# How the residual tile kept for the expert stage is produced on GpSimd, and the waits around its two source buffers

A Trainium2 kernel in raw Bass, reviewed for correctness before it was run.

## The reference

~~~python
import numpy as np
import jax
import jax.numpy as jnp
def _softmax(x, axis=-1):
    return jax.nn.softmax(x, axis=axis)
def _gelu(x):
    return jax.nn.gelu(x, approximate=True)
def _silu(x):
    return jax.nn.silu(x)
def _sigmoid(x):
    return jax.nn.sigmoid(x)
def _layernorm(x, axis=-1, eps=1e-05):
    m = jnp.mean(x, axis=axis, keepdims=True)
    v = jnp.var(x, axis=axis, keepdims=True)
    return (x - m) / jnp.sqrt(v + eps)
def _scatter_add(tgt, idx, src, axis=0):
    return tgt.at[idx].add(src)
def _segment_sum(src, seg, n):
    return jax.ops.segment_sum(src, seg, n)
kernel_name = 'mk_vit_tower_cls_d1_tok_img256_r4_590122'
def setup_inputs(seed: int=0):
    np.random.seed(seed)
    _w = jnp.asarray
    def _rec_inputs():
        import jax
        import jax.numpy as jnp
        _rk = jax.random.key(seed)
        x = -0.000202321 + 1.00025 * jax.random.normal(jax.random.fold_in(_rk, 1), (16, 64, 56, 56), jnp.float32)
        cls_tok = 0.02 * jax.random.normal(jax.random.fold_in(_rk, 5), (1, 1, 64), jnp.float32)
        return (x, cls_tok)
    x, cls_tok = _rec_inputs()
    def _L0_tok_setup():
        import jax, jax.numpy as jnp
        import numpy as np
        B, C, H, W = (8, 64, 56, 56)
        K = 3
        def _unfold3x3(x):
            b, c, h, w = x.shape
            xp = jnp.pad(x, ((0, 0), (0, 0), (1, 1), (1, 1)))
            patches = jnp.stack([xp[:, :, i:i + h, j:j + w] for i in range(K) for j in range(K)], axis=2)
            return patches.reshape(b, c * K * K, h * w).transpose(0, 2, 1)
        key = jax.random.key(seed)
        ks = jax.random.split(key, 8)
        d = C * K * K
        s1 = 1.0 / np.sqrt(d)
        s2 = 1.0 / np.sqrt(C)
        return {'x': jax.random.normal(ks[0], (B, C, H, W), jnp.float32), 'W1': jax.random.uniform(ks[1], (d, C), jnp.float32, -s1, s1), 'b1': jax.random.uniform(ks[2], (C,), jnp.float32, -s1, s1), 'W2': jax.random.uniform(ks[3], (C, d), jnp.float32, -s2, s2), 'b2': jax.random.uniform(ks[4], (d,), jnp.float32, -s2, s2), 'W3': jax.random.uniform(ks[5], (d, C), jnp.float32, -s1, s1), 'b3': jax.random.uniform(ks[6], (C,), jnp.float32, -s1, s1)}
    _L0_tok_all = _L0_tok_setup()
    _L0_tok_in = {k: v for k, v in _L0_tok_all.items() if k in ('W1', 'b1', 'W2', 'b2', 'W3', 'b3')}
    del _L0_tok_all
    def _L0_attn_setup():
        import jax, jax.numpy as jnp
        import numpy as np
        EPS_NORM = 1e-06
        EPS_ATTN = 1e-06
        HEADS = 8
        def rmsnorm(x, w):
            ms = jnp.mean(x * x, axis=-1, keepdims=True)
            return w * (x * jax.lax.rsqrt(ms + EPS_NORM))
        def linear_attention(x, w_qkv, w_out, b_out):
            B, N, D = x.shape
            hd = D // HEADS
            qkv = (x @ w_qkv).reshape(B, N, 3, HEADS, hd)
            q, k, v = (qkv[:, :, 0], qkv[:, :, 1], qkv[:, :, 2])
            q = jax.nn.elu(q) + 1.0
            k = jax.nn.elu(k) + 1.0
            kv = jnp.einsum('bnhd,bnhm->bhdm', k, v)
            z = 1.0 / (jnp.einsum('bnhd,bhd->bnh', q, k.sum(axis=1)) + EPS_ATTN)
            out = jnp.einsum('bnhd,bhdm,bnh->bnhm', q, kv, z)
            out = out.reshape(B, N, D)
            return out @ w_out + b_out
        key = jax.random.key(seed)
        ks = jax.random.split(key, 4)
        B, N, D = (16, 2048, 64)
        x = jax.random.normal(ks[0], (B, N, D), dtype=jnp.float32)
        w_norm1 = jnp.ones((D,), dtype=jnp.float32)
        w_qkv = jax.random.normal(ks[1], (D, 3 * D), dtype=jnp.float32) * 0.02
        w_out = jax.random.normal(ks[2], (D, D), dtype=jnp.float32) * 0.02
        b_out = jnp.zeros((D,), dtype=jnp.float32)
        w_norm2 = jnp.ones((D,), dtype=jnp.float32)
        return {'x': x, 'w_norm1': w_norm1, 'w_qkv': w_qkv, 'w_out': w_out, 'b_out': b_out, 'w_norm2': w_norm2}
    _L0_attn_all = _L0_attn_setup()
    _L0_attn_in = {k: v for k, v in _L0_attn_all.items() if k in ('w_norm1', 'w_qkv', 'w_out', 'b_out', 'w_norm2')}
    del _L0_attn_all
    def _L0_ffn_setup():
        import jax, jax.numpy as jnp
        import numpy as np
        E, D, H, TOP_K = (6, 64, 64, 2)
        ROUTER_H = D // 2
        key = jax.random.key(seed)
        ks = jax.random.split(key, 12)
        s = 1.0 / np.sqrt(D)
        sh = 1.0 / np.sqrt(H)
        sr = 1.0 / np.sqrt(ROUTER_H)
        return {'features': jax.random.normal(ks[0], (8, 1024, D), dtype=jnp.float32), 'router_w1': jax.random.uniform(ks[1], (D, ROUTER_H), jnp.float32, -s, s), 'router_b1': jnp.zeros((ROUTER_H,), jnp.float32), 'router_w2': jax.random.uniform(ks[2], (ROUTER_H, E), jnp.float32, -sr, sr), 'router_b2': jnp.zeros((E,), jnp.float32), 'expert_w1': jax.random.uniform(ks[3], (E, D, H), jnp.float32, -s, s), 'expert_b1': jnp.zeros((E, H), jnp.float32), 'expert_w2': jax.random.uniform(ks[4], (E, H, H), jnp.float32, -sh, sh), 'expert_b2': jnp.zeros((E, H), jnp.float32), 'expert_w3': jax.random.uniform(ks[5], (E, H, D), jnp.float32, -sh, sh), 'expert_b3': jnp.zeros((E, D), jnp.float32)}
    _L0_ffn_all = _L0_ffn_setup()
    _L0_ffn_in = {k: v for k, v in _L0_ffn_all.items() if k in ('router_w1', 'router_b1', 'router_w2', 'router_b2', 'expert_w1', 'expert_b1', 'expert_w2', 'expert_b2', 'expert_w3', 'expert_b3')}
    del _L0_ffn_all
    return {'x': x, 'cls_tok': cls_tok, 'L0_tok_W1': _L0_tok_in['W1'], 'L0_tok_b1': _L0_tok_in['b1'], 'L0_tok_W2': _L0_tok_in['W2'], 'L0_tok_b2': _L0_tok_in['b2'], 'L0_tok_W3': _L0_tok_in['W3'], 'L0_tok_b3': _L0_tok_in['b3'], 'L0_attn_w_norm1': _L0_attn_in['w_norm1'], 'L0_attn_w_qkv': _L0_attn_in['w_qkv'], 'L0_attn_w_out': _L0_attn_in['w_out'], 'L0_attn_b_out': _L0_attn_in['b_out'], 'L0_attn_w_norm2': _L0_attn_in['w_norm2'], 'L0_ffn_router_w1': _L0_ffn_in['router_w1'], 'L0_ffn_router_b1': _L0_ffn_in['router_b1'], 'L0_ffn_router_w2': _L0_ffn_in['router_w2'], 'L0_ffn_router_b2': _L0_ffn_in['router_b2'], 'L0_ffn_expert_w1': _L0_ffn_in['expert_w1'], 'L0_ffn_expert_b1': _L0_ffn_in['expert_b1'], 'L0_ffn_expert_w2': _L0_ffn_in['expert_w2'], 'L0_ffn_expert_b2': _L0_ffn_in['expert_b2'], 'L0_ffn_expert_w3': _L0_ffn_in['expert_w3'], 'L0_ffn_expert_b3': _L0_ffn_in['expert_b3']}
def reference(x, cls_tok, L0_tok_W1, L0_tok_b1, L0_tok_W2, L0_tok_b2, L0_tok_W3, L0_tok_b3, L0_attn_w_norm1, L0_attn_w_qkv, L0_attn_w_out, L0_attn_b_out, L0_attn_w_norm2, L0_ffn_router_w1, L0_ffn_router_b1, L0_ffn_router_w2, L0_ffn_router_b2, L0_ffn_expert_w1, L0_ffn_expert_b1, L0_ffn_expert_w2, L0_ffn_expert_b2, L0_ffn_expert_w3, L0_ffn_expert_b3):
    import jax
    import jax.numpy as jnp
    def _L0_tok_ref(x, W1, b1, W2, b2, W3, b3):
        import jax, jax.numpy as jnp
        import numpy as np
        B, C, H, W = (8, 64, 56, 56)
        K = 3
        def _unfold3x3(x):
            b, c, h, w = x.shape
            xp = jnp.pad(x, ((0, 0), (0, 0), (1, 1), (1, 1)))
            patches = jnp.stack([xp[:, :, i:i + h, j:j + w] for i in range(K) for j in range(K)], axis=2)
            return patches.reshape(b, c * K * K, h * w).transpose(0, 2, 1)
        t = _unfold3x3(x)
        h1 = jax.nn.relu(jnp.einsum('bld,dc->blc', t, W1) + b1)
        s = jax.nn.sigmoid(jnp.einsum('blc,cd->bld', h1, W2) + b2)
        out = jnp.einsum('bld,dc->blc', t * s, W3) + b3
        return out
    def _L0_attn_ref(x, w_norm1, w_qkv, w_out, b_out, w_norm2):
        import jax, jax.numpy as jnp
        import numpy as np
        EPS_NORM = 1e-06
        EPS_ATTN = 1e-06
        HEADS = 8
        def rmsnorm(x, w):
            ms = jnp.mean(x * x, axis=-1, keepdims=True)
            return w * (x * jax.lax.rsqrt(ms + EPS_NORM))
        def linear_attention(x, w_qkv, w_out, b_out):
            B, N, D = x.shape
            hd = D // HEADS
            qkv = (x @ w_qkv).reshape(B, N, 3, HEADS, hd)
            q, k, v = (qkv[:, :, 0], qkv[:, :, 1], qkv[:, :, 2])
            q = jax.nn.elu(q) + 1.0
            k = jax.nn.elu(k) + 1.0
            kv = jnp.einsum('bnhd,bnhm->bhdm', k, v)
            z = 1.0 / (jnp.einsum('bnhd,bhd->bnh', q, k.sum(axis=1)) + EPS_ATTN)
            out = jnp.einsum('bnhd,bhdm,bnh->bnhm', q, kv, z)
            out = out.reshape(B, N, D)
            return out @ w_out + b_out
        h = x + linear_attention(rmsnorm(x, w_norm1), w_qkv, w_out, b_out)
        return h + rmsnorm(h, w_norm2)
    def _L0_ffn_ref(features, router_w1, router_b1, router_w2, router_b2, expert_w1, expert_b1, expert_w2, expert_b2, expert_w3, expert_b3):
        import jax, jax.numpy as jnp
        import numpy as np
        E, D, H, TOP_K = (6, 64, 64, 2)
        ROUTER_H = D // 2
        rh = jax.nn.relu(features @ router_w1 + router_b1)
        expert_logits = jax.nn.softmax(rh @ router_w2 + router_b2, axis=-1)
        top_w, top_i = jax.lax.top_k(expert_logits, TOP_K)
        routing_weights = jax.nn.softmax(top_w, axis=-1)
        h1 = jax.nn.relu(jnp.einsum('bsd,edh->bseh', features, expert_w1) + expert_b1)
        h2 = jax.nn.relu(jnp.einsum('bseh,ehf->bsef', h1, expert_w2) + expert_b2)
        expert_out = jnp.einsum('bsef,efo->bseo', h2, expert_w3) + expert_b3
        sel = jnp.take_along_axis(expert_out, top_i[:, :, :, None], axis=2)
        combined = jnp.sum(sel * routing_weights[..., None], axis=2)
        return combined
    h = _L0_tok_ref(x, L0_tok_W1, L0_tok_b1, L0_tok_W2, L0_tok_b2, L0_tok_W3, L0_tok_b3)
    h = jnp.concatenate([jnp.broadcast_to(cls_tok, (h.shape[0], 1, h.shape[2])), h], axis=1)
    h = h + _L0_attn_ref(_layernorm(h, axis=-1), L0_attn_w_norm1, L0_attn_w_qkv, L0_attn_w_out, L0_attn_b_out, L0_attn_w_norm2)
    h = h + _L0_ffn_ref(_layernorm(h, axis=-1), L0_ffn_router_w1, L0_ffn_router_b1, L0_ffn_router_w2, L0_ffn_router_b2, L0_ffn_expert_w1, L0_ffn_expert_b1, L0_ffn_expert_w2, L0_ffn_expert_b2, L0_ffn_expert_w3, L0_ffn_expert_b3)
    return h
_drawn_inputs = setup_inputs
def setup_inputs(seed=0):
    import zlib
    import numpy as np
    out = dict(_drawn_inputs(seed))
    spreads = {'L0_attn_w_norm1': (1.0, 0.6),
     'L0_attn_b_out': (0.0, 0.1),
     'L0_attn_w_norm2': (1.0, 0.2),
     'L0_ffn_router_b1': (0.0, 0.451),
     'L0_ffn_router_b2': (0.0, 0.3),
     'L0_ffn_expert_b1': (0.0, 0.8),
     'L0_ffn_expert_b2': (0.0, 0.65),
     'L0_ffn_expert_b3': (0.0, 0.287)}
    factors = {'cls_tok': 38.438, 'L0_tok_b1': 8.0, 'L0_attn_w_qkv': 8.0, 'L0_attn_w_out': 8.0}
    for name, (base, spread) in spreads.items():
        noise = np.random.default_rng([zlib.crc32(name.encode()), seed]).standard_normal(out[name].shape)
        drawn = base * np.exp(spread * noise) if base else spread * noise
        out[name] = jnp.asarray(drawn.astype(out[name].dtype))
    for name, factor in factors.items():
        out[name] = (out[name] * factor).astype(out[name].dtype)
    return out
~~~

## The kernel before

This version passed the check below.

Parts that the change does not touch are left out, as marked.

~~~python
from contextlib import ExitStack
import numpy as np
import concourse.bass as bass
from concourse import mybir
F32 = mybir.dt.float32
F32R = mybir.dt.float32r
I32 = mybir.dt.int32
ALU = mybir.AluOpType
ACT = mybir.ActivationFunctionType
AX_X = mybir.AxisListType.X
B, C, H, W = 16, 64, 56, 56
HEADS, HD = 8, 8
E, RH = 6, 32
TOKENS = H * W + 1
P = 128
PW = W + 2
ROWS = 8
CHUNKS = H // ROWS
N = ROWS * W
TILE, NT = 112, 4
PAIRS = B // 2
NCLS = PAIRS
UNITS = 9
XC_LEN = 9 * PW + W
XR_LEN = 7 * PW + W
EPS_LN, EPS_RMS, EPS_ATT = 1e-5, 1e-6, 1e-6
OFFSET_PAIRS = [((0, 0), (0, 1)), ((1, 0), (1, 1)), ((2, 0), (2, 1)), ((0, 2), (1, 2))]
LAST_OFFSET = (2, 2)
# ... lines 29 to 41 left out
COLS, PACK_W = columns()
SPLIT_W = COLS["eb3"][1]
def build(nc, xpad, pack, out):
    ctx = ExitStack()
    with ctx:
        def sb(name, shape, dt=F32):
            return ctx.enter_context(nc.sbuf_tensor(name, shape, dt))
        def sem(name):
            return ctx.enter_context(nc.semaphore(name))
# ... lines 51 to 107 left out
        rx_b = sb("rx_b", [TILE, NT * P])
        sum_b = sb("sum_b", [P, N])
        nrm_b = sb("nrm_b", [P, N])
        h3 = sb("h3", [P, N])
        h3_ffn = sb("h3_ffn", [P, N])
        sq_c = sb("sq_c", [P, N])
        xc_b = sb("xc_b", [P, N])
# ... lines 115 to 120 left out
        G = NT * 2
# ... lines 122 to 136 left out
        ps = ctx.enter_context(nc.psum_tensor("ps", [P, 8, 512], F32))
        S0, S1, L0, L1, M0, F5, F6, F7 = range(8)
        KV = (F7, F5)
# ... lines 140 to 155 left out
        (h1_set, h1lo_set, gated_set, xca_set, var_set, rxa_set, hn_set, u_set, eq1_set, qf_set, ek1_set, kf_set,
         kvsum_set, kvm_set, clsden_set, clsatt_set) = (
            sem(n) for n in ("h1_set", "h1lo_set", "gated_set", "xca_set", "var_set", "rxa_set", "hn_set", "u_set",
                             "eq1_set", "qf_set", "ek1_set", "kf_set", "kvsum_set", "kvm_set", "clsden_set",
                             "clsatt_set"))
        (den_set, zed_set, att_set, h2_set, msb_set, rxb_set, nrm_set, h3_set, xcb_set, varb_set, rxc_set, y_set,
         ylo_set, gate_step, gh_set, res_set) = (
            sem(n) for n in ("den_set", "zed_set", "att_set", "h2_set", "msb_set", "rxb_set", "nrm_set", "h3_set",
                             "xcb_set", "varb_set", "rxc_set", "y_set", "ylo_set", "gate_step", "gh_set",
                             "res_set"))
        rstda_set, rmsb_set, rstdb_set, sumb_set, h3f_set = (
            sem(n) for n in ("rstda_set", "rmsb_set", "rstdb_set", "sumb_set", "h3f_set"))
        GATE_STEPS = 24
        SETUP_DVE = 7
# ... lines 170 to 182 left out
        FULL, CLS = (NT, TILE), (1, NCLS)
        block = ctx.enter_context(nc.Block())
        @block.sync
        def _(sp):
# ... lines 187 to 209 left out
            def load_cur(c, t):
                at, before, stored = reg(c * N), reg(t + 0), reg(48 * t + 48)
                sp.wait_ge(h3_set, before)
                sp.wait_ge(attn_done, before)
                sp.wait_ge(ring_stored, stored)
# ... lines 215 to 217 left out
            def store_ring(c, s, t):
                at, now = reg(c * N), reg(s + 1)
                loaded = None if t is None else reg(48 * t)
                if t is not None:
                    sp.wait_ge(cur_loaded, loaded)
                sp.wait_ge(h_set, now)
# ... lines 224 to 237 left out
            def image(i, first=False, a=True):
# ... lines 239 to 243 left out
                store_ring(CHUNKS - 1, s - 1, None if first else t - 1)
                if not first:
                    store_out(i - 2, CHUNKS - 2, t - 2)
                if a:
                    load_x(i, 1, s + 1)
                load_cur(1, t + 1)
                if a:
                    store_ring(0, s, t)
                if not first:
                    store_out(i - 2, CHUNKS - 1, t - 1)
                with sp.Fori(2, CHUNKS) as c:
# ... lines 255 to 276 left out
        def _(pe):
# ... lines 278 to 321 left out
            def center_a(s, geo, h):
                n = geo[0] * geo[1]
                if s is not 0:
                    pe.wait_ge(h_set, s + 1)
                    pe.wait_ge(kvsum_set, s)
# ... lines 327 to 339 left out
            def kv_prod(s, geo, t=None):
                nt, tw = geo
                if t is not None:
                    pe.wait_ge(y_set, t + 1)
                for k in range(nt):
# ... lines 345 to 362 left out
            def attention(t, s, f):
                pe.wait_ge(cur_loaded, 48 * t)
                if f is not None:
                    pe.wait_ge(res_set, f)
                if s is not None:
                    pe.wait_ge(kf_set, 2 * s)
                for k in range(NT):
# ... lines 370 to 373 left out
            def att_channels(t, f):
                pe.wait_ge(att_set, 2 * t + 2)
                if f is not None:
                    pe.wait_ge(outt_set, f)
                to_channels(F6, att, FULL).then_inc(attc_done, 1)
# ... lines 379 to 390 left out
            def center_b(t, geo):
                n = geo[0] * geo[1]
                pe.wait_ge(h3_set, t + 1)
                pe.matmul(bank(M0, n), cst("center"), h3[:, 0:n], start=True, stop=True).then_inc(ctrb_done, 1)
            def var_mean_b(t, geo):
                pe.wait_ge(sqc_set, t + 1)
# ... lines 397 to 400 left out
            def router(t, geo, s):
                n = geo[0] * geo[1]
                if s is not None:
                    pe.wait_ge(kf_set, 2 * s)
                pe.wait_ge(yhi_set, 2 * t + 2)
# ... lines 406 to 451 left out
            def expert_bias(t, geo, tb):
                n = geo[0] * geo[1]
                pe.wait_ge(gatesc_set, t + 1)
                if tb is not None:
                    pe.wait_ge(sqc_set, tb + 1)
                pe.matmul(bank(M0, n), hi_of("eb3")[0:4 * E], gates_c[:, 0:n], start=True, stop=False)
# ... lines 458 to 470 left out
            def step(s, t, f, geo_t=FULL, geo_f=FULL):
                a, b, x = s is not None, t is not None, f is not None
                if a: w1(s)
                if b and geo_t is FULL: attention(t, s, f)
# ... lines 475 to 544 left out
        def _(act):
# ... lines 546 to 585 left out
            def square_b(t, geo):
                n = geo[0] * geo[1]
                act.wait_ge(h2_set, t + 1)
                act.activation(sq_b[:, 0:n], h2[:, 0:n], ACT.Square).then_inc(sqb_set, 1)
            def center_b(t, geo):
                act.wait_ge(ctrb_done, t + 1)
                center_square(M0, xc_b, sq_c, geo, xcb_set, sqc_set)
            def y_hi(t, geo, f):
                n = geo[0] * geo[1]
                act.wait_ge(y_set, t + 1)
                if f is not None:
                    act.wait_ge(fh1_done, E * (f + 1))
                for img in range(2):
                    act.activation(ys[img][half(img), 0:n], y[half(img), 0:n], ACT.Copy).then_inc(yhi_set, 1)
            def router_relu(t, geo):
                n = geo[0] * geo[1]
                act.wait_ge(router_done, t + 1)
                act.activation(rh[:, 0:n], ps[0:2 * RH, F7, 0:n], ACT.Relu,
                               bias=cst("rb1")[0:2 * RH]).then_inc(rh_set, 1)
            def gate_exp(t, geo):
                nt, tw = geo
                w = 2 * nt * E
                act.wait_ge(gate_step, GATE_STEPS * t + 3)
                act.activation(g_exp[0:tw, 0:w], g_shift[0:tw, 0:w], ACT.Exp).then_inc(gexp_set, 1)
            def gate_exp_top(t, geo):
                nt, tw = geo
                act.wait_ge(gate_step, GATE_STEPS * t + 15)
                act.activation(g_ed[0:tw, 0:2 * nt], g_dif[0:tw, 0:2 * nt], ACT.Exp).then_inc(ged_set, 1)
            def gates_copy(t, geo):
                n = geo[0] * geo[1]
                act.wait_ge(gt_done, t + 1)
                act.activation(gates_c[:, 0:n], ps[0:4 * E, F7, 0:n], ACT.Copy).then_inc(gatesc_set, 1)
            def relu1(t, geo, j):
                n = geo[0] * geo[1]
                act.wait_ge(fh1_done, E * t + j + 1)
                act.wait_ge(fh2_done, E * t + j - 1)
                act.activation(f1[j % 2][:, 0:n], bank(S0, n), ACT.Relu,
                               bias=cst("eb1")[:, j // 2:j // 2 + 1]).then_inc(f1_set, 1)
            def relu2(t, geo, j):
                n = geo[0] * geo[1]
                act.wait_ge(fh2_done, E * t + j + 1)
                act.wait_ge(gh_set, E * t + j - 1)
                act.activation(f2[j % 2][:, 0:n], bank(S1, n), ACT.Relu,
                               bias=cst("eb2")[:, j // 2:j // 2 + 1]).then_inc(f2_set, 1)
            def out_copy(t, geo):
                nt, tw = geo
                act.wait_ge(outt_done, t + 1)
                act.wait_ge(out_stored, 32 * t)
                act.activation(out_t[0:tw, 0:nt * P], ps[0:tw, F6, 0:nt * P], ACT.Copy).then_inc(outt_set, 1)
            def step(s, t, f, geo_t=FULL, geo_f=FULL):
                a, b, x = s is not None, t is not None, f is not None
                if a: unfold_hidden(s)
                if x: router_relu(f, geo_f)
                if a: gate_tanh(s, 0); gate_tanh(s, 1)
                if b and geo_t is FULL: att_copy(t)
                if b and geo_t is CLS:
                    act.wait_ge(clsatt_set, PAIRS)
                    act.wait_ge(wo_done, t)
                    act.activation(att_c[:, 0:NCLS], cls_att[:, :], ACT.Copy).then_inc(attc_set, 1)
                if x: gate_exp(f, geo_f)
                if a: gate_tanh(s, 2)
                if b: square_b(t, geo_t)
                if a: gate_tanh(s, 3); gate_tanh(s, 4); gate_tanh(s, 5)
                if x: gate_exp_top(f, geo_f)
                if a: gate_tanh(s, 6); gate_tanh(s, 7)
                if a: gate_tanh(s, 8)
                if x: gates_copy(f, geo_f)
                if b: center_b(t, geo_t)
                if a: unfold_out(s)
                if x: relu1(f, geo_f, 0); relu1(f, geo_f, 1); relu2(f, geo_f, 0)
                if a: center_a(s, FULL)
                if x: relu1(f, geo_f, 2); relu2(f, geo_f, 1)
                if x: relu1(f, geo_f, 3); relu2(f, geo_f, 2)
                if x: relu1(f, geo_f, 4); relu2(f, geo_f, 3)
                if a: exp_q(s, FULL)
                if x: relu1(f, geo_f, 5)
                if a: exp_k(s, FULL)
                if x: relu2(f, geo_f, 4); relu2(f, geo_f, 5)
                if b: y_hi(t, geo_t, f)
                if x: out_copy(f, geo_f)
            act.wait_ge(pack_loaded, 16)
            act.activation(b2_half[:, :], cst("b2"), ACT.Copy, scale=0.5).then_inc(setup_act, 1)
            act.activation(w3_half[:, :], cst("w3"), ACT.Copy, scale=0.5).then_inc(setup_act, 1)
            act.wait_ge(setup_act, 2)
            act.sem_inc(th_set, UNITS)
            act.sem_inc(h1_set, 1)
            act.sem_inc(xcb_set, 1)
            act.sem_inc(h_set, 1)
            for s_ in (attc_set, sqb_set, sqc_set, rh_set, gexp_set, ged_set, gatesc_set, outt_set):
                act.sem_inc(s_, 1)
            act.sem_inc(yhi_set, 2)
            act.sem_inc(f1_set, E)
            act.sem_inc(f2_set, E)
            act.wait_ge(setup_dve, SETUP_DVE)
            center_a(0, CLS)
            exp_q(0, CLS)
            exp_k(0, CLS)
            with act.Fori(0, CHUNKS) as c:
                step(c + 1, None, None)
            step(CHUNKS + 1, 1, None)
            with act.Fori(1, CHUNKS) as c:
                step(c + (CHUNKS + 1), c + 1, c + 0)
            with act.Fori(2, PAIRS) as i:
                with act.Fori(0, CHUNKS) as c:
                    s = i * CHUNKS + c + 1
                    step(s, s - CHUNKS, s - (CHUNKS + 1))
            with act.Fori(0, CHUNKS) as c:
                t = c + ((PAIRS - 1) * CHUNKS + 1)
                step(None, t, t - 1)
            last = PAIRS * CHUNKS
            step(None, last + 1, last, CLS, FULL)
            step(None, None, last + 1, FULL, CLS)
        @block.gpsimd
        def _(pool):
            def power(dst, src, n, tw):
                return pool.tensor_tensor(dst[0:tw, 0:n], src[0:tw, 0:n], exponent[0:tw, 0:n], ALU.pow)
            def rstd_a_(s, geo):
                nt, tw = geo
                pool.wait_ge(var_set, 2 * s + 2)
                power(rstd_a, var_a, 4 * nt, tw).then_inc(rstda_set, 1)
            def sum_b_(t, geo, h):
                n = geo[0] * geo[1]
                pool.wait_ge(h2_set, t + 1)
                pool.wait_ge(h3_set, t)
                pool.tensor_tensor(sum_b[:, 0:n], h[:, 0:n], h2[:, 0:n], ALU.add).then_inc(sumb_set, 1)
            def rms_b_(t, geo):
                nt, tw = geo
                pool.wait_ge(msb_set, t + 1)
                power(rms_b, ms_b, 2 * nt, tw).then_inc(rmsb_set, 1)
            def rstd_b_(t, geo):
                nt, tw = geo
                pool.wait_ge(varb_set, t + 1)
                power(rstd_b, var_b, 2 * nt, tw).then_inc(rstdb_set, 1)
            def keep_h3(f, geo):
                n = geo[0] * geo[1]
                pool.wait_ge(h3_set, f + 1)
                pool.wait_ge(res_set, f)
                pool.tensor_copy(h3_ffn[:, 0:n], h3[:, 0:n]).then_inc(h3f_set, 1)
            def step(s, t, f, geo_t=FULL, geo_f=FULL, h=cur[0]):
                if f is not None:
                    keep_h3(f, geo_f)
                if t is not None:
                    sum_b_(t, geo_t, h)
                    rms_b_(t, geo_t)
                    rstd_b_(t, geo_t)
                if s is not None:
                    rstd_a_(s, FULL)
            pool.wait_ge(setup_dve, SETUP_DVE)
            for s_ in (sumb_set, rmsb_set, rstdb_set, h3f_set):
                pool.sem_inc(s_, 1)
            rstd_a_(0, CLS)
            with pool.Fori(0, CHUNKS) as c:
                step(c + 1, None, None)
            step(CHUNKS + 1, 1, None)
            with pool.Fori(1, CHUNKS) as c:
                step(c + (CHUNKS + 1), c + 1, c + 0)
            with pool.Fori(2, PAIRS) as i:
                with pool.Fori(0, CHUNKS) as c:
                    s = i * CHUNKS + c + 1
                    step(s, s - CHUNKS, s - (CHUNKS + 1))
            with pool.Fori(0, CHUNKS) as c:
                t = c + ((PAIRS - 1) * CHUNKS + 1)
                step(None, t, t - 1)
            last = PAIRS * CHUNKS
            step(None, last + 1, last, CLS, FULL, cls_h)
            step(None, None, last + 1, FULL, CLS)
        @block.vector
        def _(dve):
            def unfold_hidden(s):
                dve.wait_ge(h1_set, s + 1)
                dve.wait_ge(s_done, UNITS * s)
                for img in range(2):
                    dve.tensor_copy(h1s[img][half(img), :], h1[half(img), :]).then_inc(h1hi_set, 1)
                for img in range(2):
                    dve.wait_ge(h1hi_set, 2 * s + 1 + img)
                    dve.tensor_tensor(h1s[img][half(1 - img), :], h1[half(img), :],
                                      h1s[img][half(img), :].bitcast(F32), ALU.subtract).then_inc(h1lo_set, 1)
            def gate_pixels(s, u):
                dve.wait_ge(th_set, UNITS * s + u + 1)
                dve.wait_ge(w3_done, UNITS * s + u - 2)
                dve.scalar_tensor_tensor(as_rows(gated[u % 3][:, :]), as_rows(th[u % 3][:, :]), 1.0, x_view(u),
                                         ALU.add, ALU.mult).then_inc(gated_set, 1)
            def deviations_a(s, geo):
                nt, tw = geo
                n = 2 * nt
                dve.wait_ge(vara_done, s + 1)
                dve.tensor_scalar(var_a[0:tw, 0:n], ps[0:tw, L0, 0:n], EPS_LN, None, ALU.add).then_inc(var_set, 1)
                dve.tensor_scalar(var_a[0:tw, n:2 * n], ps[0:tw, L0, 0:n], 1.0 + EPS_RMS, EPS_LN * EPS_RMS,
                                  ALU.mult, ALU.add).then_inc(var_set, 1)
            def spread_copy(dst, src, nt, tw, done):
                return dve.tensor_copy(dst.rearrange("p (g c) -> p g c", c=C),
                                       src.unsqueeze(2).to_broadcast([tw, 2 * nt, C])).then_inc(done, 1)
            def spread_a(s, geo):
                nt, tw = geo
                dve.wait_ge(rstda_set, s + 1)
                for k in range(2):
                    spread_copy(rx_a[0:tw, k, 0:nt * P], rstd_a[0:tw, 2 * nt * k:2 * nt * (k + 1)], nt, tw, rxa_set)
            def normed_a(s, geo, hn):
                n = geo[0] * geo[1]
                dve.wait_ge(rxa_done, s + 1)
                dve.wait_ge(xca_set, s + 1)
                if s is not 0:
                    dve.wait_ge(ring_stored, 48 * s)
                dve.tensor_tensor(hn[:, 0:n], xc_a[:, 0:n], bank(L1, n), ALU.mult).then_inc(hn_set, 1)
                dve.tensor_tensor(u_a[:, 0:n], xc_a[:, 0:n], bank(L0, n), ALU.mult).then_inc(u_set, 1)
            def elu_q(s, geo, q):
                n = geo[0] * geo[1]
                dve.wait_ge(eq_set, s + 1)
                dve.tensor_scalar(eq1[:, 0:n], eq[:, 0:n], 1.0, None, ALU.min).then_inc(eq1_set, 1)
                dve.wait_ge(eq1_set, s + 1)
                dve.scalar_tensor_tensor(q[:, 0:n], bank(L1, n), 1.0, eq1[:, 0:n], ALU.add, ALU.max).then_inc(qf_set, 1)
            def elu_k(s, geo):
                nt, tw = geo
                dve.wait_ge(ek_set, 2 * s + 2)
                dve.wait_ge(v_set, s + 1)
                dve.tensor_scalar(ek1[0:tw, 0:nt, :], ek[0:tw, 0:nt, :], 1.0, None, ALU.min).then_inc(ek1_set, 1)
                dve.wait_ge(ek1_set, s + 1)
                for b in range((nt + 1) // 2):
                    k = min(2, nt - 2 * b)
                    src = ps[0:tw, KV[b], 0:2 * P * k].rearrange("p (k c) -> p k c", k=k)
                    dve.scalar_tensor_tensor(k_tok[0:tw, 2 * b:2 * b + k, :], src[:, :, 0:P], 1.0,
                                             ek1[0:tw, 2 * b:2 * b + k, :], ALU.add, ALU.max).then_inc(kf_set, 1)
                if nt == 1:
                    dve.sem_inc(kf_set, 1)
            def sum_kv(s):
                dve.wait_ge(kvp_done, s + 1)
                if s is 0:
                    dve.tensor_copy(kv_cls[:, :], bank(L1, P + 2)).then_inc(kvsum_set, 1)
                else:
                    dve.wait_ge(kvsum_set, s)
                    dve.tensor_tensor(kv_sum[:, :], kv_sum[:, :], bank(L1, P + 2), ALU.add).then_inc(kvsum_set, 1)
            def image_end(i, s, t):
                dve.wait_ge(kvsum_set, s)
                if t is not None:
                    dve.wait_ge(attn_done, t)
                    dve.wait_ge(clsatt_set, i)
                lo, _ = COLS["head_mask"]
                dve.tensor_tensor(kv_m[:, 0:P], kv_sum[:, 0:P], packed[:, lo:lo + P], ALU.mult)
                dve.tensor_scalar(kv_m[:, P:], packed[:, lo + P:lo + P + 2 * HEADS], kv_sum[:, P:P + 1], None,
                                  ALU.mult)
                dve.tensor_scalar(k_m[:, :], packed[:, lo:lo + P], kv_sum[:, P:P + 1], None,
                                  ALU.mult).then_inc(kvm_set, 1)
                dve.wait_ge(kvm_set, i + 1)
                dve.tensor_copy(kv_sum[:, :], kv_cls[:, :]).then_inc(clsden_set, 1)
                dve.wait_ge(clsatt_done, i + 1)
                dve.tensor_scalar(cls_den[:, 0:1], ps[:, L1, 1:2], EPS_ATT, None, ALU.add).then_inc(clsden_set, 1)
                dve.wait_ge(clsden_set, 3 * i + 2)
                dve.reciprocal(cls_den[:, 1:2], cls_den[:, 0:1]).then_inc(clsden_set, 1)
                dve.wait_ge(clsden_set, 3 * i + 3)
                dve.tensor_tensor(cls_att[:, bass.ds(i, 1)], cls_den[:, 1:2], ps[:, L1, 0:1],
                                  ALU.mult).then_inc(clsatt_set, 1)
            def attended(t):
                dve.wait_ge(attn_done, t + 1)
                wide = P + 2 * HEADS
                for b in range(2):
                    src = ps[0:TILE, M0 + b, 0:2 * wide].rearrange("p (k c) -> p k c", k=2)
                    dve.tensor_scalar(den[:, 32 * b:32 * b + 32].rearrange("p (k c) -> p k c", k=2),
                                      src[:, :, P:wide], EPS_ATT, None, ALU.add).then_inc(den_set, 1)
                dve.wait_ge(den_set, 2 * t + 2)
                dve.reciprocal(zed[:, :], den[:, :]).then_inc(zed_set, 1)
                dve.wait_ge(zed_set, t + 1)
                for k in range(NT):
                    src = ps[0:TILE, M0 + k // 2, wide * (k % 2):wide * (k % 2) + P]
                    op = dve.tensor_tensor(att[:, k * P:(k + 1) * P].rearrange("p (h c) -> p h c", c=HD),
                                           zed[:, 16 * k:16 * k + 16].unsqueeze(2).to_broadcast([TILE, 16, HD]),
                                           src.rearrange("p (h c) -> p h c", c=HD), ALU.mult)
                    if k % 2 == 1:
                        op.then_inc(att_set, 1)
            def residual(t, geo, hn):
                n = geo[0] * geo[1]
                dve.wait_ge(wo_done, t + 1)
                dve.wait_ge(sumb_set, t)
                dve.scalar_tensor_tensor(h2[:, 0:n], bank(M0, n), cst("bo"), hn[:, 0:n], ALU.add,
                                         ALU.add).then_inc(h2_set, 1)
            def mean_sq_b(t, geo):
                nt, tw = geo
                dve.wait_ge(ms_done, t + 1)
                dve.tensor_scalar(ms_b[0:tw, 0:2 * nt], ps[0:tw, F5, 0:2 * nt], EPS_RMS, None,
                                  ALU.add).then_inc(msb_set, 1)
            def spread_b(t, geo):
                nt, tw = geo
                dve.wait_ge(rmsb_set, t + 1)
                spread_copy(rx_b[0:tw, 0:nt * P], rms_b[0:tw, 0:2 * nt], nt, tw, rxb_set)
            def block_out(t, geo, f):
                n = geo[0] * geo[1]
                dve.wait_ge(rxb_done, t + 1)
                dve.scalar_tensor_tensor(nrm_b[:, 0:n], h2[:, 0:n], cst("norm2"), bank(F5, n), ALU.mult,
                                         ALU.mult).then_inc(nrm_set, 1)
                dve.wait_ge(nrm_set, t + 1)
                dve.wait_ge(sumb_set, t + 1)
                if f is not None:
                    dve.wait_ge(h3f_set, f + 1)
                dve.tensor_tensor(h3[:, 0:n], nrm_b[:, 0:n], sum_b[:, 0:n], ALU.add).then_inc(h3_set, 1)
            def variance_b(t, geo):
                nt, tw = geo
                dve.wait_ge(varb_done, t + 1)
                dve.tensor_scalar(var_b[0:tw, 0:2 * nt], ps[0:tw, F5, 0:2 * nt], EPS_LN, None,
                                  ALU.add).then_inc(varb_set, 1)
            def spread_c(t, geo):
                nt, tw = geo
                dve.wait_ge(rstdb_set, t + 1)
                spread_copy(rx_c[0:tw, 0:nt * P], rstd_b[0:tw, 0:2 * nt], nt, tw, rxc_set)
            def normed_b(t, geo):
                n = geo[0] * geo[1]
                dve.wait_ge(rxc_done, t + 1)
                dve.wait_ge(xcb_set, t + 1)
                dve.tensor_tensor(y[:, 0:n], xc_b[:, 0:n], bank(F5, n), ALU.mult).then_inc(y_set, 1)
            def normed_b_lo(t, geo):
                n = geo[0] * geo[1]
                dve.wait_ge(y_set, t + 1)
                for img in range(2):
                    dve.wait_ge(yhi_set, 2 * t + 1 + img)
                    dve.tensor_tensor(ys[img][half(1 - img), 0:n], y[half(img), 0:n],
                                      ys[img][half(img), 0:n].bitcast(F32), ALU.subtract).then_inc(ylo_set, 1)
            def gates_part(t, geo, part):
                nt, tw = geo
                g, w = 2 * nt, 2 * nt * E
                def flat(x):
                    return x[0:tw, 0:w]
                def grp(x):
                    return x[0:tw, 0:w].rearrange("p (g e) -> p g e", e=E)
                def one(x):
                    return x[0:tw, 0:g]
                def wide(x):
                    return x[0:tw, 0:g].unsqueeze(2).to_broadcast([tw, g, E])
                def after(k):
                    dve.wait_ge(gate_step, GATE_STEPS * t + k)
                if part == 0:
                    dve.wait_ge(logit_done, t + 1)
                    dve.tensor_tensor(flat(g_logit), ps[0:tw, F7, 0:w], cst("rb2")[0:tw, 0:w],
                                      ALU.add).then_inc(gate_step, 1)
                    after(1)
                    dve.tensor_reduce(one(g_max), grp(g_logit), AX_X, ALU.max).then_inc(gate_step, 1)
                    after(2)
                    dve.tensor_tensor(grp(g_shift), grp(g_logit), wide(g_max), ALU.subtract).then_inc(gate_step, 1)
                    return
                if part == 1:
                    dve.wait_ge(gexp_set, t + 1)
                    dve.tensor_reduce(one(g_tot), grp(g_exp), AX_X, ALU.add).then_inc(gate_step, 1)
                    after(4)
                    dve.reciprocal(one(g_inv), one(g_tot)).then_inc(gate_step, 1)
                    after(5)
                    dve.tensor_tensor(grp(g_p), grp(g_exp), wide(g_inv), ALU.mult).then_inc(gate_step, 1)
                    after(6)
                    dve.tensor_reduce(one(g_top), grp(g_p), AX_X, ALU.max).then_inc(gate_step, 1)
                    return
                if part == 2:
                    after(7)
                    dve.tensor_tensor(grp(g_e1), grp(g_p), wide(g_top), ALU.is_equal).then_inc(gate_step, 1)
                    after(8)
                    dve.tensor_tensor(flat(g_w1), flat(g_e1), cst("order")[0:tw, 0:w], ALU.mult).then_inc(gate_step, 1)
                    after(9)
                    dve.tensor_reduce(one(g_i1), grp(g_w1), AX_X, ALU.max).then_inc(gate_step, 1)
                    after(10)
                    dve.tensor_tensor(grp(g_o1), grp(g_w1), wide(g_i1), ALU.is_equal).then_inc(gate_step, 1)
                    after(11)
                    dve.scalar_tensor_tensor(flat(g_rest), flat(g_o1), -4.0, flat(g_p), ALU.mult,
                                             ALU.add).then_inc(gate_step, 1)
                    return
                if part == 3:
                    after(12)
                    dve.tensor_reduce(one(g_top2), grp(g_rest), AX_X, ALU.max).then_inc(gate_step, 1)
                    after(13)
                    dve.tensor_tensor(grp(g_e2), grp(g_rest), wide(g_top2), ALU.is_equal).then_inc(gate_step, 1)
                    dve.tensor_tensor(one(g_dif), one(g_top2), one(g_top), ALU.subtract).then_inc(gate_step, 1)
                    after(14)
                    dve.tensor_tensor(flat(g_w2), flat(g_e2), cst("order")[0:tw, 0:w], ALU.mult).then_inc(gate_step, 1)
                    after(16)
                    dve.tensor_reduce(one(g_i2), grp(g_w2), AX_X, ALU.max).then_inc(gate_step, 1)
                    after(17)
                    dve.tensor_tensor(grp(g_o2), grp(g_w2), wide(g_i2), ALU.is_equal).then_inc(gate_step, 1)
                    return
                dve.wait_ge(ged_set, t + 1)
                dve.tensor_scalar(one(g_one), one(g_ed), 1.0, None, ALU.add).then_inc(gate_step, 1)
                after(19)
                dve.reciprocal(one(g_r1), one(g_one)).then_inc(gate_step, 1)
                after(20)
                dve.tensor_tensor(one(g_r2), one(g_r1), one(g_ed), ALU.mult)
                dve.tensor_tensor(grp(g_a), grp(g_o1), wide(g_r1), ALU.mult).then_inc(gate_step, 1)
                after(21)
                dve.tensor_tensor(grp(g_b), grp(g_o2), wide(g_r2), ALU.mult).then_inc(gate_step, 1)
                after(22)
                dve.tensor_tensor(flat(g_sum), flat(g_a), flat(g_b), ALU.add)
                by_tile = g_sum[0:tw, 0:w].rearrange("p (n e) -> p n e", n=nt)
                dve.tensor_tensor(g_parts[0:tw, 0:nt, 0, :], g_a[0:tw, 0:w].rearrange("p (n e) -> p n e", n=nt),
                                  g_b[0:tw, 0:w].rearrange("p (n e) -> p n e", n=nt), ALU.add).then_inc(gate_step, 1)
                after(23)
                dve.tensor_tensor(g_parts[0:tw, 0:nt, 1, :], by_tile, g_parts[0:tw, 0:nt, 0, :].bitcast(F32),
                                  ALU.subtract).then_inc(gate_step, 1)
            def gate_hidden(t, geo, j):
                n = geo[0] * geo[1]
                dve.wait_ge(f2_set, E * t + j + 1)
                dve.wait_ge(fgb_done, E * t + j + 1)
                dve.wait_ge(fw3_done, E * t + j - 2)
                dve.tensor_tensor(gh[j % 3][:, 0:n], f2[j % 2][:, 0:n], bank(F6, n), ALU.mult).then_inc(gh_set, 1)
            def result(t, geo):
                n = geo[0] * geo[1]
                dve.wait_ge(fw3_done, E * (t + 1))
                dve.wait_ge(outt_done, t)
                dve.wait_ge(h3f_set, t + 1)
                dve.tensor_tensor(res[:, 0:n], h3_ffn[:, 0:n], bank(M0, n), ALU.add).then_inc(res_set, 1)
            def step(s, t, f, geo_t=FULL, geo_f=FULL, hn=cur[1]):
                a, b, x = s is not None, t is not None, f is not None
                if a: unfold_hidden(s)
                if b and geo_t is FULL: attended(t)
                if a: gate_pixels(s, 0)
                if x: gates_part(f, geo_f, 0)
                if a: gate_pixels(s, 1)
                if x: gates_part(f, geo_f, 1)
                if a: gate_pixels(s, 2)
                if b: residual(t, geo_t, hn)
                if x: gates_part(f, geo_f, 2)
                if a: gate_pixels(s, 3)
                if b: mean_sq_b(t, geo_t)
                if x: gates_part(f, geo_f, 3)
                if a: gate_pixels(s, 4); gate_pixels(s, 5)
                if x: gates_part(f, geo_f, 4)
                if a: gate_pixels(s, 6)
                if b: spread_b(t, geo_t)
                if a: gate_pixels(s, 7)
                if b: block_out(t, geo_t, f)
                if a: gate_pixels(s, 8)
                if b: variance_b(t, geo_t)
                if x: gate_hidden(f, geo_f, 0)
                if a: deviations_a(s, FULL)
                if x: gate_hidden(f, geo_f, 1)
                if b: spread_c(t, geo_t)
# ... lines 1013 to 1034 left out
            dve.sem_inc(gated_set, UNITS)
            for s_ in (den_set, den_set, zed_set, att_set, att_set, h2_set, msb_set, rxb_set, nrm_set, h3_set,
                       varb_set, rxc_set, y_set, res_set):
                dve.sem_inc(s_, 1)
# ... lines 1039 to 1070 left out
def kernel(**inputs):
# ... lines 1072 to 1135 left out
    put("order", np.tile(np.arange(E, 0, -1, dtype=f32), (P, 2 * NT)))
    put("rb2", np.tile(a["L0_ffn_router_b2"], (P, 2 * NT)))
    put("cls", np.tile(np.concatenate([a["cls_tok"].reshape(C)] * 2)[:, None], (1, NCLS)))
# ... lines 1139 to 1147 left out
    ap_x = nc.dram_tensor("xpad", xpad.shape, F32, kind="ExternalInput").ap()
    ap_p = nc.dram_tensor("pack", pack.shape, F32, kind="ExternalInput").ap()
    ap_o = nc.dram_tensor("out", (B, TOKENS, C), F32, kind="ExternalOutput").ap()
# ... lines 1151 to 1154 left out
~~~

## The change

The expert stage needs the block output of unit `f` after `h3` has moved on to the next unit, so GpSimd keeps it in `h3_ffn`. This version forms `h3_ffn` directly as `nrm_b + sum_b`, the same sum VectorE computes for `h3`, so GpSimd need not wait for VectorE's add and `h3` has one reader fewer. The guard `h3f_set` moves ahead of the next write of `nrm_b`, and a GpSimd wait on the same semaphore protects `sum_b`.

~~~diff
--- before.py
+++ after.py
@@ -717,15 +717,18 @@
                 pool.wait_ge(varb_set, t + 1)
                 power(rstd_b, var_b, 2 * nt, tw).then_inc(rstdb_set, 1)
             def keep_h3(f, geo):
                 n = geo[0] * geo[1]
-                pool.wait_ge(h3_set, f + 1)
+                pool.wait_ge(nrm_set, f + 1)
+                pool.wait_ge(sumb_set, f + 1)
                 pool.wait_ge(res_set, f)
-                pool.tensor_copy(h3_ffn[:, 0:n], h3[:, 0:n]).then_inc(h3f_set, 1)
+                pool.tensor_tensor(h3_ffn[:, 0:n], nrm_b[:, 0:n], sum_b[:, 0:n], ALU.add).then_inc(h3f_set, 1)
             def step(s, t, f, geo_t=FULL, geo_f=FULL, h=cur[0]):
                 if f is not None:
                     keep_h3(f, geo_f)
                 if t is not None:
+                    if f is not None:
+                        pool.wait_ge(h3f_set, f + 1)
                     sum_b_(t, geo_t, h)
                     rms_b_(t, geo_t)
                     rstd_b_(t, geo_t)
                 if s is not None:
@@ -868,14 +871,14 @@
                 spread_copy(rx_b[0:tw, 0:nt * P], rms_b[0:tw, 0:2 * nt], nt, tw, rxb_set)
             def block_out(t, geo, f):
                 n = geo[0] * geo[1]
                 dve.wait_ge(rxb_done, t + 1)
+                if f is not None:
+                    dve.wait_ge(h3f_set, f + 1)
                 dve.scalar_tensor_tensor(nrm_b[:, 0:n], h2[:, 0:n], cst("norm2"), bank(F5, n), ALU.mult,
                                          ALU.mult).then_inc(nrm_set, 1)
                 dve.wait_ge(nrm_set, t + 1)
                 dve.wait_ge(sumb_set, t + 1)
-                if f is not None:
-                    dve.wait_ge(h3f_set, f + 1)
                 dve.tensor_tensor(h3[:, 0:n], nrm_b[:, 0:n], sum_b[:, 0:n], ALU.add).then_inc(h3_set, 1)
             def variance_b(t, geo):
                 nt, tw = geo
                 dve.wait_ge(varb_done, t + 1)
~~~

## The check

The check is the build for the chip, then a run in the instruction-level simulator with its race detector on. The run must end, and the outputs must be finite and agree with the reference within bounds. The ways it can end:

A. it passes
B. a data race: two accesses to the same memory (SBUF, PSUM or DRAM) that nothing orders, a PSUM bank conflict among them
C. a semaphore race: a wait that different increments can meet, or an increment or clear that is not ordered with a wait and can change what the wait sees
D. deadlock or hang: instructions wait on each other for ever, whether the build finds the cycle, the simulator stops, or the run times out
E. NaN or inf turns up in an output or on the way
F. wrong values: finite, but they differ from the reference by more than the check allows
G. a read of memory that was never written or still holds another tile's data, or an access out of bounds
H. the build refuses the kernel: no space, an operand or instruction that the hardware rules do not allow, or a check of the builder such as low-precision accumulation
I. the chip stops the program with an error

## The review, before the run

**Unit numbering.** `nrm_set`, `h3_set`, `res_set`, `sumb_set` and `h3f_set` each receive one `sem_inc` at setup. The first real unit is `t = 1`, so work on unit k leaves each of them at k+1. In every step with both present, `t = f + 1`. The trips are t=1 with no f, then t=2..7 with f=1..6. Next come t=8..49 with f=7..48, t=50..56 with f=49..55, then (57, 56) with the CLS shape for t. The last step has f=57 alone. GpSimd and VectorE show the same sequence.

**`nrm_b`, the place deserving least trust.** It gains a reader on a second engine.
- RAW: `keep_h3(f)` waits `pool.wait_ge(nrm_set, f + 1)`, which only the `scalar_tensor_tensor` of `block_out(f)` can bring to f+1.
- WAR: `block_out(t)` overwrites `nrm_b`. It now executes `dve.wait_ge(h3f_set, f + 1)` before that write, and `keep_h3(f)` raises `h3f_set` to f+1. For f=1 the wait is for 2, which the setup value of 1 cannot meet.
- At t=1, `f is None` skips the wait, and no GpSimd read has happened yet.
- Leaving the wait in its old place, after the `nrm_b` write, would have been a race. The move closes it.

**`sum_b`.** GpSimd writes it in `sum_b_(f)` and now reads it one step later.
- RAW on the same engine: the Trainium skill's "GPSIMD Engine Reference" says consecutive Pool instructions are no barrier between the cores. Each core keeps to its own partitions here, and `pool.wait_ge(sumb_set, f + 1)` orders the pair anyway.
- WAR on the same engine: `pool.wait_ge(h3f_set, f + 1)` stands before `sum_b_(t)`.
- WAR against VectorE's `h3` add of the previous unit: `sum_b_` still waits `h3_set >= t`, which equals f+1. The wait removed from `keep_h3` is therefore repeated before any overwrite.

**`h3_ffn`.** `result(f-1)` reads it, and `pool.wait_ge(res_set, f)` holds the next write. `result(f)` waits `h3f_set >= f+1`. Both are unchanged.

**`h3`.** GpSimd no longer reads it, so it needs no `h3f_set` guard of its own. The remaining shown reader is TensorE's `center_b`. VectorE's `normed_b(t-1)` waits `xcb_set`, which ACT raises after `ctrb_done`, so that read has ended before `h3` of unit t is written.

**`cur[0]`.** `load_cur` relies on `h3_set` to mean that `sum_b_` has finished reading. `block_out` still waits `sumb_set >= t+1` before the instruction that raises `h3_set`, so this holds.

**Deadlock.** `keep_h3(f)` needs `nrm_set` from `block_out(f)` and `res_set` from `result(f-1)`, both in VectorE's previous step. It also needs `sumb_set` from GpSimd's own previous step. None depends on `block_out(t)`, so waiting one instruction earlier on VectorE closes no cycle. GpSimd's self-wait on `h3f_set` is met by the instruction just before it. In the last step GpSimd needs `nrm_set` 58, `sumb_set` 58 and `res_set` 57. All are reached by step (57, 56).

**Semaphore races.** In the code shown, each of these semaphores is raised by one engine only. `nrm_set` cannot run past f+1 before GpSimd's wait has been met, because the next increment sits behind `h3f_set >= f+1`.

**Shapes.** `keep_h3(56, FULL)` reads 448 columns. `sum_b_(57, CLS)` and `block_out(57, CLS)` overwrite only columns 0:8, after the waits. `keep_h3(57, CLS)` reads exactly the 8 columns just written. No stale or unwritten column is read.

**Numerics and legality.** All three operands are `[P, N]` float32 tensors in SBUF, with no PSUM operand on GpSimd. The same fp32 addition on another engine gives the same residual. The router path still comes from `h3`. GpSimd already issues `tensor_tensor` with `ALU.add`, and waits on `f + 1` expressions already existed.

Chances: A 95%, B 2%, C 0.5%, D 1%, E 0.2%, F 0.5%, G 0.2%, H 0.5%, I 0.1%.

Forecast: A

## The result

The version passed the check.

## An earlier try

An earlier version of this change failed with a data race:

~~~text
RaceCondition: Single-core race (core 0)
WRITE(sum_b) without proper synchronization with prior op READ(sum_b) which is Pool instruction #18, but this WRITE is only synchronized with Pool instructions through #17.
Prior Instruction I-2716 :  PL TensorTensor wait:S[res_set]>=R[Pool_Pool___fori_2706_i_snap_2709] out=[dt.float32@h3_ffn_set:[[448, 128], [1, 448]]] in=[dt.float32@nrm_b_set:[[448, 128], [1, 448]], dt.float32@sum_b_set:[[448, 128], [1, 448]]] op=AluOpType.add  update:S[h3f_set]++1
Current Instruction I-2721 :  PL TensorTensor wait:S[h3_set]>=R[Pool_tmp_2711] out=[dt.float32@sum_b_set:[[448, 128], [1, 448]]] in=[dt.float32@cur_h_set:[[448, 128], [1, 448]], dt.float32@h2_set:[[448, 128], [1, 448]]] op=AluOpType.add  update:S[sumb_set]++1
~~~

From that version to this one:

~~~diff
--- before.py
+++ after.py
@@ -720,18 +720,20 @@
                 n = geo[0] * geo[1]
                 pool.wait_ge(nrm_set, f + 1)
                 pool.wait_ge(sumb_set, f + 1)
                 pool.wait_ge(res_set, f)
                 pool.tensor_tensor(h3_ffn[:, 0:n], nrm_b[:, 0:n], sum_b[:, 0:n], ALU.add).then_inc(h3f_set, 1)
             def step(s, t, f, geo_t=FULL, geo_f=FULL, h=cur[0]):
                 if f is not None:
                     keep_h3(f, geo_f)
                 if t is not None:
+                    if f is not None:
+                        pool.wait_ge(h3f_set, f + 1)
                     sum_b_(t, geo_t, h)
                     rms_b_(t, geo_t)
                     rstd_b_(t, geo_t)
                 if s is not None:
                     rstd_a_(s, FULL)
             pool.wait_ge(setup_dve, SETUP_DVE)
             for s_ in (sumb_set, rmsb_set, rstdb_set, h3f_set):
                 pool.sem_inc(s_, 1)
             rstd_a_(0, CLS)
~~~

## Which parts matter

Each of these was run through the same check:

- the change without its part at lines 721 to 723 (from `pool.wait_ge(h3_set, f + 1)`) of the kernel before: passed the check
- the change without its part at lines 728 to 728 (from `sum_b_(t, geo_t, h)`) of the kernel before: failed with a data race ("RaceCondition: Single-core race (core 0) / WRITE(sum_b) without proper synchronization with prior op READ(sum_b) which is Pool instruction #18, but this WRITE is only synchronized with Pool instructions through #17. / Prior Instruction I-2716 :  PL TensorTensor wait:S[res_set]>=R[Pool_Pool___fori_2706_i_snap_2709] out=[dt.float32@h3_ffn_set:[[448, 128], [1, 448]]] in=[dt.float32@nrm_b_set:[[448, 128], [1, 448]], dt.float32@sum_b_set:[[448, 128], [1, 448]]] op=AluOpType.add  update:S[h3f_set]++1")
- the change without its part at lines 872 to 872 (from `dve.scalar_tensor_tensor(nrm_b[:, 0:n], h2[:, 0:n], cst("norm2"), bank`) of the kernel before: passed the check

## Why

**`sum_b`, reader then writer on GpSimd.** This is the place the runs single out. The change makes `keep_h3` read `sum_b`, and the same step then calls `sum_b_`, which overwrites it. In the kernel before, `keep_h3` only copied `h3`, so the two Pool instructions shared no buffer.

The ordering comes from `pool.wait_ge(h3f_set, f + 1)`, placed between them. `keep_h3(f)` itself raises `h3f_set` to f+1: setup gives 1, and f = 1 makes it 2. The wait therefore holds the write until the read is complete.

Two runs of the same code, since the earlier try lacks exactly this part, confirm that this line carries weight. The earlier try, and the change without its part at line 728, both failed with the same message: "WRITE(sum_b) without proper synchronization with prior op READ(sum_b) which is Pool instruction #18, but this WRITE is only synchronized with Pool instructions through #17." The prior instruction writes `h3_ffn` from `nrm_b` and `sum_b`, so it is `keep_h3`. The current one writes `sum_b` from `cur_h` and `h2`, so it is `sum_b_`. The detector did not accept program order on one engine as an ordering.

**`sum_b` against VectorE's `h3` add.** `keep_h3` no longer waits for `h3_set`, but `sum_b_` still has `pool.wait_ge(h3_set, t)`, and t = f + 1. VectorE's read of the old sum has therefore ended before the overwrite. Removing that wait was not run.

**`nrm_b`.** VectorE writes it in `block_out` and GpSimd now reads it. The new value is covered by `pool.wait_ge(nrm_set, f + 1)`. Removing that wait alone was not run.

The overwrite is covered twice. One cover is the moved `dve.wait_ge(h3f_set, f + 1)` in `block_out`. The other runs through `rms_b`. With f = 7 and t = 8:
- GpSimd passes its own wait for `h3f_set` at 8 only after `keep_h3(7)` is done.
- It then runs `sum_b_(8)` and `rms_b_(8)`, and the latter raises `rmsb_set` to 9.
- VectorE's `spread_b(8)` waits `dve.wait_ge(rmsb_set, t + 1)`, which is 9, and `step` calls it before `block_out(8)`.

The chain also holds for the CLS unit, because `spread_b` runs whenever t is present.

This fits the run without the part at line 872, which passed. In that run nothing on `h3f_set` stood directly before the `nrm_b` write. The moved wait is thus redundant while the Pool wait stands.

**`h3`.** GpSimd no longer reads it, so `block_out` needs no `h3f_set` wait directly before the `h3` add. In the run without the part at lines 721 to 723, the old copy of `h3` stayed, and that passed too. The earlier wait still precedes the `h3` write, so it protects that reader as well.

**Values.** `h3_ffn` is the float32 sum of the same two tensors that form `h3`, over the same columns. The outputs agreed with the reference within bounds.

**Progress.** `keep_h3(f)` needs only `block_out(f)`, `result(f-1)` and `sum_b_(f)`, all from the previous step, and the run ended.

**Not settled.** No run removes `pool.wait_ge(sumb_set, f + 1)` while `keep_h3` reads `sum_b`. The listing gives line 872 only; taking this as the insertion alone, with the old wait still deleted, is a reading of the line numbers. Whether the moved VectorE wait would be needed with the `rmsb_set` chain absent was not run.

## On a chip

The pass shows order and values under the simulator's model; nothing shown tells whether GpSimd's float32 add on the chip rounds exactly as VectorE's does. The GPSIMD reference in the Trainium skill warns about a Pool read of partitions that a different core wrote in the preceding instruction, which is not this same-lane read followed by a write, so it leaves open whether the earlier try would have gone wrong on silicon.

## The review in hindsight

The forecast was right. The deciding step was short: "WAR on the same engine: `pool.wait_ge(h3f_set, f + 1)` stands before `sum_b_(t)`." The runs show that this one line separates the passing version from the race.

One claim is wrong: "Leaving the wait in its old place, after the `nrm_b` write, would have been a race. The move closes it." The run without the part at line 872 had no `h3f_set` wait before that write and passed. The review assumed that a direct wait was the only ordering. The code shows another before any run. `spread_b` precedes `block_out` in VectorE's `step` and waits `dve.wait_ge(rmsb_set, t + 1)`. `rms_b_(t)` raises that semaphore on GpSimd, after the wait that sees `keep_h3(f)` complete.

The ranking followed from this. "`nrm_b`, the place deserving least trust" went to a buffer with two covers, while `sum_b` had only the Pool wait against its reader on the same engine. The deadlock argument and the check that `sum_b_` still waits for `h3_set` hold up.

## What to carry to other kernels

When an instruction gets new source buffers, list every later writer of those buffers, including writers on the same engine. The race detector here refused a GpSimd read followed by a GpSimd write of `sum_b` ordered by program order alone, and a wait on the reader's own semaphore cured it. Before calling a cross-engine wait essential, follow the indirect chains through other semaphores: a wait that looks decisive may be redundant, as the passing run without the VectorE wait shows.
